# Attention input x kept in a four-slot SBUF ring shared by the front LayerNorm and the residual add

A Trainium2 kernel in raw Bass, reviewed for correctness before it was run.

## The reference

~~~python
import numpy as np
import jax
import jax.numpy as jnp
def _softmax(x, axis=-1):
    return jax.nn.softmax(x, axis=axis)
def _gelu(x):
    return jax.nn.gelu(x, approximate=True)
def _silu(x):
    return jax.nn.silu(x)
def _sigmoid(x):
    return jax.nn.sigmoid(x)
def _layernorm(x, axis=-1, eps=1e-05):
    m = jnp.mean(x, axis=axis, keepdims=True)
    v = jnp.var(x, axis=axis, keepdims=True)
    return (x - m) / jnp.sqrt(v + eps)
def _scatter_add(tgt, idx, src, axis=0):
    return tgt.at[idx].add(src)
def _segment_sum(src, seg, n):
    return jax.ops.segment_sum(src, seg, n)
kernel_name = 'mk_xattn_ffn_d1_seqx_r4_8eb517'
def setup_inputs(seed: int=0):
    np.random.seed(seed)
    _w = jnp.asarray
    def _rec_inputs():
        import jax
        import jax.numpy as jnp
        _rk = jax.random.key(seed)
        x = 7.22e-05 + 1 * jax.random.normal(jax.random.fold_in(_rk, 1), (16, 256, 256), jnp.float32)
        _lenS = 256 - jax.random.randint(jax.random.fold_in(_rk, 7), (16,), 0, max(1, 256 // 4) + 1, jnp.int32)
        _lenS2 = 256 - jax.random.randint(jax.random.fold_in(_rk, 8), (16,), 0, max(1, 256 // 4) + 1, jnp.int32)
        _ctx_1024P = jax.random.normal(jax.random.fold_in(_rk, 11), (16, 16, 256), jnp.float32)
        _ctx_1024c = jax.random.dirichlet(jax.random.fold_in(_rk, 511), 0.3 * jnp.ones((16,), jnp.float32), (16, 256))
        _ctx_1024t = jnp.einsum('bsk,bkd->bsd', _ctx_1024c, _ctx_1024P)
        _ctx_1024t = _ctx_1024t * jax.lax.rsqrt(jnp.mean(jnp.square(_ctx_1024t)) + 1e-12) * 0.953939
        ctx_1024 = 4.13588e-05 + 0.999923 * (_ctx_1024t + 0.3 * jax.random.normal(jax.random.fold_in(_rk, 611), (16, 256, 256), jnp.float32))
        return (x, ctx_1024)
    x, ctx_1024 = _rec_inputs()
    def _L0_xattn_setup():
        import jax, jax.numpy as jnp
        import numpy as np
        HEADS = 8
        DIM_HEAD = 64
        key = jax.random.key(seed)
        ks = jax.random.split(key, 9)
        B, N1, N2, D = (4, 512, 512, 256)
        inner = HEADS * DIM_HEAD
        s_in = 1.0 / np.sqrt(D)
        s_inner = 1.0 / np.sqrt(inner)
        return {'x1': jax.random.normal(ks[0], (B, N1, D), jnp.float32), 'x2': jax.random.normal(ks[1], (B, N2, D), jnp.float32), 'Wq1': jax.random.normal(ks[2], (D, inner), jnp.float32) * s_in, 'Wk1': jax.random.normal(ks[3], (D, inner), jnp.float32) * s_in, 'Wv1': jax.random.normal(ks[4], (D, inner), jnp.float32) * s_in, 'Wk2': jax.random.normal(ks[5], (D, inner), jnp.float32) * s_in, 'Wv2': jax.random.normal(ks[6], (D, inner), jnp.float32) * s_in, 'Wo': jax.random.normal(ks[7], (inner, D), jnp.float32) * s_inner, 'bo': jnp.zeros((D,), jnp.float32)}
    _L0_xattn_all = _L0_xattn_setup()
    _L0_xattn_in = {k: v for k, v in _L0_xattn_all.items() if k in ('Wq1', 'Wk1', 'Wv1', 'Wk2', 'Wv2', 'Wo', 'bo')}
    del _L0_xattn_all
    def _L0_ffn_setup():
        import jax, jax.numpy as jnp
        import numpy as np
        D_MODEL = 256
        EXPERT_DIM = 512
        N_EXPERTS = 8
        LN_EPS = 1e-05
        def _bit_quant(W):
            scale = jnp.clip(jnp.mean(jnp.abs(W), axis=-1, keepdims=True), 1e-05, None)
            w_q = jnp.clip(jnp.round(W / scale), -1.0, 1.0) * scale
            return W + jax.lax.stop_gradient(w_q - W)
        key = jax.random.key(seed)
        ks = jax.random.split(key, 7)
        x = jax.random.normal(ks[0], (4, 512, D_MODEL), dtype=jnp.float32)
        shared_w1 = jax.random.normal(ks[1], (EXPERT_DIM, D_MODEL), dtype=jnp.float32) / np.sqrt(EXPERT_DIM)
        shared_w2 = jax.random.normal(ks[2], (D_MODEL, EXPERT_DIM), dtype=jnp.float32) / np.sqrt(D_MODEL)
        expert_w1 = jax.random.normal(ks[3], (N_EXPERTS, EXPERT_DIM, D_MODEL), dtype=jnp.float32) / np.sqrt(EXPERT_DIM)
        expert_w2 = jax.random.normal(ks[4], (N_EXPERTS, D_MODEL, EXPERT_DIM), dtype=jnp.float32) / np.sqrt(D_MODEL)
        router_w = 0.02 * jax.random.normal(ks[5], (N_EXPERTS, D_MODEL), dtype=jnp.float32)
        ln_gamma = jnp.ones((D_MODEL,), dtype=jnp.float32)
        ln_beta = jnp.zeros((D_MODEL,), dtype=jnp.float32)
        return {'x': x, 'shared_w1': shared_w1, 'shared_w2': shared_w2, 'expert_w1': expert_w1, 'expert_w2': expert_w2, 'router_w': router_w, 'ln_gamma': ln_gamma, 'ln_beta': ln_beta}
    _L0_ffn_all = _L0_ffn_setup()
    _L0_ffn_in = {k: v for k, v in _L0_ffn_all.items() if k in ('shared_w1', 'shared_w2', 'expert_w1', 'expert_w2', 'router_w', 'ln_gamma', 'ln_beta')}
    del _L0_ffn_all
    return {'x': x, 'ctx_1024': ctx_1024, 'L0_xattn_Wq1': _L0_xattn_in['Wq1'], 'L0_xattn_Wk1': _L0_xattn_in['Wk1'], 'L0_xattn_Wv1': _L0_xattn_in['Wv1'], 'L0_xattn_Wk2': _L0_xattn_in['Wk2'], 'L0_xattn_Wv2': _L0_xattn_in['Wv2'], 'L0_xattn_Wo': _L0_xattn_in['Wo'], 'L0_xattn_bo': _L0_xattn_in['bo'], 'L0_ffn_shared_w1': _L0_ffn_in['shared_w1'], 'L0_ffn_shared_w2': _L0_ffn_in['shared_w2'], 'L0_ffn_expert_w1': _L0_ffn_in['expert_w1'], 'L0_ffn_expert_w2': _L0_ffn_in['expert_w2'], 'L0_ffn_router_w': _L0_ffn_in['router_w'], 'L0_ffn_ln_gamma': _L0_ffn_in['ln_gamma'], 'L0_ffn_ln_beta': _L0_ffn_in['ln_beta']}
def reference(x, ctx_1024, L0_xattn_Wq1, L0_xattn_Wk1, L0_xattn_Wv1, L0_xattn_Wk2, L0_xattn_Wv2, L0_xattn_Wo, L0_xattn_bo, L0_ffn_shared_w1, L0_ffn_shared_w2, L0_ffn_expert_w1, L0_ffn_expert_w2, L0_ffn_router_w, L0_ffn_ln_gamma, L0_ffn_ln_beta):
    import jax
    import jax.numpy as jnp
    def _L0_xattn_ref(x1, x2, Wq1, Wk1, Wv1, Wk2, Wv2, Wo, bo):
        import jax, jax.numpy as jnp
        import numpy as np
        HEADS = 8
        DIM_HEAD = 64
        h, d = (HEADS, DIM_HEAD)
        scale = d ** (-0.5)
        B, N1, _ = x1.shape
        N2 = x2.shape[1]
        def split_heads(t, n):
            return t.reshape(B, n, h, d)
        q1 = split_heads(x1 @ Wq1, N1)
        k1 = split_heads(x1 @ Wk1, N1)
        v1 = split_heads(x1 @ Wv1, N1)
        k2 = split_heads(x2 @ Wk2, N2)
        v2 = split_heads(x2 @ Wv2, N2)
        k = jnp.concatenate([k1, k2], axis=1)
        v = jnp.concatenate([v1, v2], axis=1)
        sim = jnp.einsum('bihd,bjhd->bhij', q1.astype(jnp.float32), k.astype(jnp.float32)) * scale
        attn = jax.nn.softmax(sim, axis=-1)
        out = jnp.einsum('bhij,bjhd->bihd', attn, v)
        out = out.reshape(B, N1, h * d)
        return out @ Wo + bo
    def _L0_ffn_ref(x, shared_w1, shared_w2, expert_w1, expert_w2, router_w, ln_gamma, ln_beta):
        import jax, jax.numpy as jnp
        import numpy as np
        D_MODEL = 256
        EXPERT_DIM = 512
        N_EXPERTS = 8
        LN_EPS = 1e-05
        def _bit_quant(W):
            scale = jnp.clip(jnp.mean(jnp.abs(W), axis=-1, keepdims=True), 1e-05, None)
            w_q = jnp.clip(jnp.round(W / scale), -1.0, 1.0) * scale
            return W + jax.lax.stop_gradient(w_q - W)
        mu = jnp.mean(x, axis=-1, keepdims=True)
        var = jnp.mean(jnp.square(x - mu), axis=-1, keepdims=True)
        h = (x - mu) / jnp.sqrt(var + LN_EPS) * ln_gamma + ln_beta
        sw1, sw2 = (_bit_quant(shared_w1), _bit_quant(shared_w2))
        shared_out = jax.nn.silu(jnp.einsum('btd,fd->btf', h, sw1)) @ sw2.T
        probs = jax.nn.softmax(h @ router_w.T, axis=-1)
        top_prob = jnp.max(probs, axis=-1)
        top_idx = jnp.argmax(probs, axis=-1)
        ew1, ew2 = (_bit_quant(expert_w1), _bit_quant(expert_w2))
        h1 = jax.nn.silu(jnp.einsum('btd,efd->ebtf', h, ew1))
        eo = jnp.einsum('ebtf,edf->ebtd', h1, ew2)
        gate = jax.nn.one_hot(top_idx, N_EXPERTS, dtype=h.dtype) * top_prob[..., None]
        routed_out = jnp.einsum('ebtd,bte->btd', eo, gate)
        return shared_out + routed_out
    x = x + _L0_xattn_ref(_layernorm(x, axis=-1), ctx_1024, L0_xattn_Wq1, L0_xattn_Wk1, L0_xattn_Wv1, L0_xattn_Wk2, L0_xattn_Wv2, L0_xattn_Wo, L0_xattn_bo)
    x = x + _L0_ffn_ref(_layernorm(x, axis=-1), L0_ffn_shared_w1, L0_ffn_shared_w2, L0_ffn_expert_w1, L0_ffn_expert_w2, L0_ffn_router_w, L0_ffn_ln_gamma, L0_ffn_ln_beta)
    return x
_drawn_inputs = setup_inputs
def setup_inputs(seed=0):
    import zlib
    import numpy as np
    out = dict(_drawn_inputs(seed))
    spreads = {'L0_xattn_bo': (0.0, 0.1), 'L0_ffn_ln_gamma': (1.0, 0.2), 'L0_ffn_ln_beta': (0.0, 0.296)}
    factors = {}
    for name, (base, spread) in spreads.items():
        noise = np.random.default_rng([zlib.crc32(name.encode()), seed]).standard_normal(out[name].shape)
        drawn = base * np.exp(spread * noise) if base else spread * noise
        out[name] = jnp.asarray(drawn.astype(out[name].dtype))
    for name, factor in factors.items():
        out[name] = (out[name] * factor).astype(out[name].dtype)
    return out
~~~

## The kernel before

This version passed the check below.

Parts that the change does not touch are left out, as marked.

~~~python
from contextlib import ExitStack
import concourse.bass as bass
from concourse import mybir
F32 = mybir.dt.float32
F16 = mybir.dt.float16
F32R = mybir.dt.float32r
I32 = mybir.dt.int32
U32 = mybir.dt.uint32
ALU = mybir.AluOpType
ACT = mybir.ActivationFunctionType
AX = mybir.AxisListType
P = 128
B, T, D = 16, 256, 256
HEADS, DH = 8, 64
INNER = HEADS * DH
KEYS = 2 * T
DC = D // P
IC = INNER // P
TB = T // P
KB = KEYS // P
UNITS = TB * HEADS
E, FW = 8, 512
FC = FW // P
EPS = 1e-5
QSCALE = DH ** -0.5
HSCALE = 16.0
RSCALE = 64.0
WSCALE = 64.0
TILES = B * TB
SLOTS = TILES + E - 1
RING = 16
OUTS = 8
HT_RING = 4
LEAD = 2
ABSENT = 8192
ROOM = B * T + P
WIDTH = D + 8
PROB, TOKEN = D, D + 1
RANK, SCORE = D + 64, D + 128
FC_CTX, FC_X, Q0, K0, Q1, K1, V2, V3, K2, K3, V0, V1 = range(12)
FRONT = 12
K_JOBS = (K0, K1, K2, K3)
V_JOBS = {V0: 0, V1: 1, V2: 2, V3: 3}
NU = B * UNITS
LAG = 4
PT_RING = 6
PROBS_RING = 3
HL_RING = 4
FRONT_AT = {FC_CTX: -12, FC_X: -11, Q0: -10, K0: -9, Q1: -7, K1: -7, V2: -5, V3: -4, K2: -2, K3: -1, V0: 0, V1: 2}
LOAD_C, LOAD_X, LOAD_RAW = -28, -28, -20
STATS_X, RS_X, NORM_X = -17, -13, -12
SUM_W, SCALE_W, TURN_W = -16, -16, -10
TERN_W = (-14, -14, -14, -13, -12)
OT_AT, WO_AT = (18, 20), (19, 21)
LOAD_XB, RS_H, NORM_H, HI_H, LO_H, TURN_H = 8, 23, 25, 25, 26, 25
UP_AT = (30, 33)
SCALE_G, HI_G, LO_G = (33, 35), (34, 35), (43, 36)
EXP_AT, PROB_AT = 40, (41, 42)
COUNT_AT = 42
DOWN_AT, ADD_R, STORE_R = 44, 46, 47
SCATTER_AT = (53, 55)
EXTRA_AT = {8: (1, E, True), 25: (3, E, False), 242: (2 * E + 1, 0, False)}
EXTRA_LOAD, EXTRA_SCALE, EXTRA_TERN, EXTRA_TURN = -3, 1, (1, 2), 4
TURN_LAST, ROUTE_AT = 26, 30
WEIGHTS_AT = {-14: 0, -13: 1, -11: 2, -7: 3, -5: 4, 2: 5}
ROUTER_W, SHARED_ROW = range(2)
PREP_AT = {3: ROUTER_W, 14: SHARED_ROW}
PREP = 2
FIRST, LAST = -17, NU + 33
EARLY_COUNT, EARLY_RANKS, EARLY_PLACE, EARLY_SCATTER = 40, 41, (42, 43), 44
LAST_T = UNITS * (B - 1)
def xattn_ffn(nc, x, ctx_in, wq1, wk1, wv1, wk2, wv2, wo, bo, sw1, sw2, ew1, ew2, router_w, gamma, beta, out):
    rows = nc.dram_tensor("rows", [E * ROOM, WIDTH], F32, kind="Internal").ap()
    with ExitStack() as ctx:
        def sb(name, shape, dt):
            return ctx.enter_context(nc.sbuf_tensor(name, shape, dt))
        def bank(name):
            return ctx.enter_context(nc.psum_tensor(name, [P, 512], F32))
        def sem(name):
            return ctx.enter_context(nc.semaphore(name))
# ... lines 81 to 90 left out
        wo_lo = sb("wo_lo", [P, IC, D], F16)
        up16 = sb("up16", [P, E + 1, DC, FW], F16)
        down16 = sb("down16", [P, E + 1, FC, D], F16)
        up_scale = sb("up_scale", [P, E + 1, FC], F32)
        down_scale = sb("down_scale", [P, E + 1, DC], F32)
        half_up = sb("half_up", [P, FC], F32)
        shared_row = sb("shared_row", [P, D], F32)
        gamma_row = sb("gamma_row", [P, D], F32)
        beta_row = sb("beta_row", [P, D], F32)
        bo_rows = sb("bo_rows", [P, D], F16)
        rw_hi = sb("rw_hi", [P, DC, E], F16)
        rw_lo = sb("rw_lo", [P, DC, E], F16)
        x_in = sb("x_in", [P, TB, D], F32)
        c_in = sb("c_in", [P, TB, D], F32)
        x1 = sb("x1", [P, TB, D], F32)
        st1 = sb("st1", [P, TB, 6], F32)
        mv1 = sb("mv1", [P, TB, 2], F32)
        ve1 = sb("ve1", [P, TB], F32)
        rs1 = sb("rs1", [P, TB], F32)
        neg_mean1 = sb("neg_mean1", [P, TB], F32)
        shift1 = sb("shift1", [P, TB], F32)
        xt_hi = sb("xt_hi", [P, DC, KEYS], F16)
        xt_lo = sb("xt_lo", [P, DC, KEYS], F16)
        q_st = sb("q_st", [P, 2, 2, IC, T], F16)
        k_st = [sb(f"k_st{i}", [P, 2, IC, KEYS], F16) for i in range(2)]
# ... lines 116 to 119 left out
        w_half = sb("w_half", [P, 2, FC], F32)
        above = sb("above", [P, 1024], F16)
        under = sb("under", [P, 1024], F16)
        probs = [sb(f"probs{i}", [P, KEYS], F32) for i in range(PROBS_RING)]
        neg_max = sb("neg_max", [P, 4], F32)
        p_split = [sb(f"p_split{i}", [P, 2, KEYS], F16) for i in range(HL_RING)]
        pt = sb("pt", [P, PT_RING, 2 * KB, P], F16)
        sums = sb("sums", [P, UNITS], F32)
        inv_sum = sb("inv_sum", [P, HEADS], F32)
        o_sb = sb("o_sb", [P, TB, INNER], F32)
        ot_hi = sb("ot_hi", [P, IC, P], F16)
        ot_lo = sb("ot_lo", [P, IC, P], F16)
        xb = sb("xb", [P, TB, D], F32)
        x2 = [sb(f"x2_{i}", [P, TB, D], F32) for i in range(2)]
        st2 = sb("st2", [P, TB, 6], F32)
        mv2 = sb("mv2", [P, TB, 2], F32)
        ve2 = sb("ve2", [P, TB], F32)
        rs2 = sb("rs2", [P, TB], F32)
        hn = sb("hn", [P, TB, D], F32)
        row = [sb(f"row{i}", [P, TB, WIDTH], F32) for i in range(2)]
        rest = [sb(f"rest{i}", [P, TB, D], F32) for i in range(2)]
        ht = sb("ht", [P, TB, 2 * DC, P], F16)
        exps = sb("exps", [P, TB, E], F32)
        hot16 = sb("hot16", [P, TB, E], F16)
        seen = [sb(f"seen{i}", [P, TB, E], F16) for i in range(2)]
# ... lines 145 to 148 left out
        dest = sb("dest", [P, TB], F32)
        dest_at = sb("dest_at", [P, TILES], U32)
        expert_down = sb("expert_down", [P, E], F32)
        token_id = sb("token_id", [P, TILES], I32)
        th = sb("th", [P, 2, T], F32)
        gate = [sb(f"gate{i}", [P, 2, T], F32) for i in range(2)]
# ... lines 155 to 158 left out
        S = [bank(f"S{i}") for i in range(4)]
        PT = S[2:4]
        O = bank("O")
        FB = [bank("FB0"), bank("FB1")]
        TBK = bank("TBK")
# ... lines 164 to 176 left out
        diag_ready = sem("diag_ready")
        x_loaded = sem("x_loaded")
        c_loaded = sem("c_loaded")
        stats1 = sem("stats1")
        var1 = sem("var1")
        ve1_ready = sem("ve1_ready")
        rs1_ready = sem("rs1_ready")
        shift1_ready = sem("shift1_ready")
        x1_ready = sem("x1_ready")
        f_full = sem("f_full")
        f_hi = sem("f_hi")
# ... lines 188 to 200 left out
        p_hi_ready = sem("p_hi_ready")
        p_lo_ready = sem("p_lo_ready")
        pt_in = [sem(f"pt_in{i}") for i in range(PT_RING)]
        pv_done = sem("pv_done")
        inv_ready = sem("inv_ready")
        normed = sem("normed")
        ot_full = sem("ot_full")
        wo_full = sem("wo_full")
        up_full = sem("up_full")
        down_full = sem("down_full")
        ot_lo_ready = sem("ot_lo_ready")
        ot_hi_ready = sem("ot_hi_ready")
        xr_loaded = sem("xr_loaded")
        x2_ready = sem("x2_ready")
        stats2 = sem("stats2")
        var2 = sem("var2")
        ve2_ready = sem("ve2_ready")
        rs2_ready = sem("rs2_ready")
        hn_ready = sem("hn_ready")
        hx_ready = sem("hx_ready")
        h_hi_ready = sem("h_hi_ready")
        h_lo_ready = sem("h_lo_ready")
        ht_in = sem("ht_in")
        route_full = sem("route_full")
        turned_full = sem("turned_full")
# ... lines 226 to 287 left out
        def tiles(eng, step):
# ... lines 289 to 294 left out
            first = lookup({})
            for k in range(-2, SLOTS + 3):
                step(k, k % RING, k // RING, lambda back, k=k: first(k, k, back))
        def tile_in_range(a):
            return not isinstance(a, int) or 0 <= a < SLOTS
        def is_static(b):
            return isinstance(b, int)
        def split_product(o, pairs):
# ... lines 303 to 305 left out
            return mm
        x_v = x.rearrange("b (t p) d -> b p t d", p=P)
        c_v = ctx_in.rearrange("b (t p) d -> b p t d", p=P)
        out_v = out.rearrange("(b t p) d -> b p t d", p=P, t=TB)
# ... lines 310 to 315 left out
        last_columns = FB[0][:, :].rearrange("p (i c t) -> p i c t", i=TB, c=DC)
        tb2 = TBK[:, :].rearrange("p (c t) -> p c t", c=2)
        landing = [k_st[0][:, 0, :, :], k_st[0][:, 1, :, :], k_st[1][:, 0, :, :], k_st[1][:, 1, :, :],
                   v_st[1][:, 0, :, :, :].rearrange("p k h d -> p k (h d)"), v_st[1][:, 1, :, :, :].rearrange("p k h d -> p k (h d)")]
# ... lines 320 to 325 left out
        def piece(n):
            room = next(a for a in spare if a[1] >= n)
            room[1] -= n
            return room[0][:, room[1]:room[1] + n]
        scale_terms = piece(2 * SLOTS * E).rearrange("p (c a e) -> p c a e", a=SLOTS, c=2)
        tile_scale = piece(SLOTS * 2).rearrange("p (a c) -> p a c", a=SLOTS)
        steps32 = piece(E * TILES).rearrange("p (e t) -> p e t", e=E)
        owner, share = (piece(SLOTS * E).rearrange("p (a e) -> p a e", e=E) for _ in range(2))
        total, tiles_of, tile_end, first_tile, row_shift, count_shift = (piece(E) for _ in range(6))
        tile_e, tile_at, tile_step, tile_left, absent = (piece(SLOTS) for _ in range(5))
        last_tile = piece(1)
        tile_ei, tile_row, absent_id, slot_id = (piece(SLOTS).bitcast(I32) for _ in range(4))
        slot_idx = slot_id.bitcast(U32)
        pad_at = piece(E).bitcast(I32)
        zeros = under[:, :].bitcast(F32)[:, 0:WIDTH]
        iota_tile = x_in[:, 0, 0:SLOTS]
        iota_tile128 = x_in[:, 0, 64:64 + SLOTS]
        room_tiles = c_in[:, 1, 0:E * TILES].rearrange("p (e t) -> p e t", e=E)
        iota_expert = x_in[:, 1, 32:32 + E]
        iota_room = x_in[:, 1, 64:64 + E]
        iota_p = x_in[:, 1, 96:97]
        ones32 = x_in[:, 1, 128:128 + TILES]
        diag_all = k_st[1][:, :, :, :].rearrange("p a b c -> p (a b c)").bitcast(F32)
        row_scales = k_st[0][:, :, :, :].rearrange("p a b c -> p (a b c)").bitcast(F32)\
            .rearrange("p (e d) -> p e d", e=E)
        g_ring = w_split[:, :, :, :, :].rearrange("p a n c m -> p (a n c m)").bitcast(F32)[:, 0:RING * WIDTH]\
            .rearrange("p (r d) -> p r d", r=RING)
        g_rows = [g_ring[:, i, :] for i in range(RING)]
        e_ht = [a[:, c, :].rearrange("p (b t) -> p b t", t=P) for a in (xt_hi, xt_lo) for c in range(DC)]
        e_up = [x1[:, 0:2, :].rearrange("p a b -> p (a b)"), x2[0][:, 0:2, :].rearrange("p a b -> p (a b)")]
        e_tanh = [xb[:, :, :].rearrange("p a b -> p (a b)"), c_in[:, :, :].rearrange("p a b -> p (a b)")]
        e_gate = [o_sb[:, 0, :], o_sb[:, 1, :]]
        e_gh = [pt[:, 4, 0:4, :].rearrange("p k t -> p (k t)"), pt[:, 4, 4:8, :].rearrange("p k t -> p (k t)")]
        e_gl = [pt[:, 5, 0:4, :].rearrange("p k t -> p (k t)"), pt[:, 5, 4:8, :].rearrange("p k t -> p (k t)")]
        OE = [O[:, 0:D], FB[1][:, 0:D]]
        e_res = [a[:, i * D:(i + 1) * D] for a, k in ((w_raw, 4), (above[:, :].bitcast(F32), 2), (under[:, :].bitcast(F32), 2))
                 for i in range(k)]
        def h16(t):
            return row[t % 2][:, :, 0:D].bitcast(F16)
        @block.sync
        def _(sp):
            sp.dma_start(c_in[:, :, :], c_v[0]).then_inc(c_loaded, 16)
            sp.dma_start(x_in[:, :, :], x_v[0]).then_inc(x_loaded, 16)
            for n, w in ((WQ, wq1), (WK1, wk1), (WK2, wk2), (WV2, wv2), (WV1, wv1)):
                sp.dma_start(landing[n].rearrange("p (c n) -> p c n", c=DC),
                             w.rearrange("(c p) n -> p c n", p=P)).then_inc(weights_in[n], 16)
            sp.dma_start(rw_raw, router_w).then_inc(rw_in, 16)
            for i in range(2):
                sp.dma_start(bo_raw[i], bo.rearrange("(a n) -> a n", a=1)).then_inc(bo_in, 16)
            sp.dma_start(gamma_row[:, :], gamma.rearrange("(a n) -> a n", a=1).broadcast_to([P, D])).then_inc(gamma_in, 16)
            sp.dma_start(beta_row[:, :], beta.rearrange("(a n) -> a n", a=1).broadcast_to([P, D])).then_inc(beta_in, 16)
            sp.dma_start(landing[5].rearrange("p (c n) -> p c n", c=IC),
                         wo.rearrange("(c p) n -> p c n", p=P)).then_inc(weights_in[5], 16)
            sp.dma_start(xb[:, :, :], x_v[0]).then_inc(xr_loaded, 16)
            def load_raw(m, e, down):
                at_least(sp, tern_ready, m)
                if e == E:
                    src = (sw2 if down else sw1).rearrange("(c p) f -> p c f", p=P)
                else:
                    src = (ew2_v if down else ew1_v)[e]
                sp.dma_start(raw_down if down else raw_up, src).then_inc(raw_loaded, 16)
            def turn_ternary(m, e, down):
                sp.wait_ge(tern_ready, m + 1)
                dst = (down16 if down else up16)[:, e, :, :].rearrange("p a (b c) -> p (a b) c", c=P)
                sp.dma_start(dst, above[:, :], transpose=True).then_inc(tern_moved, 16)
            def turn_probs(g):
# ... lines 392 to 398 left out
                if t > 0:
                    sp.wait_ge(up_full, t * 2)
                    sp.wait_ge(route_full, t)
                for i in range(TB):
                    sp.dma_start(ht[:, i, :, :], h16(t)[:, i, :], transpose=True).then_inc(ht_in, 16)
            for n in range(FIRST, LAST):
                f = due(n, LOAD_C)
                if f is not None and f > 0:
                    sp.wait_ge(f_full, (f - 1) * FRONT + FC_CTX + 1)
                    sp.dma_start(c_in[:, :, :], c_v[f]).then_inc(c_loaded, 16)
                f = due(n, LOAD_X)
                if f is not None and f > 0:
                    sp.wait_ge(x1_ready, f)
                    sp.dma_start(x_in[:, :, :], x_v[f]).then_inc(x_loaded, 16)
                f = due(n, LOAD_RAW)
                if f is not None and f > 0:
                    load_raw(matrix_of(f), f // 2, f % 2 == 1)
                if extra(n, EXTRA_LOAD):
                    load_raw(*extra(n, EXTRA_LOAD))
                t = due(n, LOAD_XB)
                if t is not None and t > 0:
                    sp.wait_ge(x2_ready, t * 2)
                    sp.dma_start(xb[:, :, :], x_v[t]).then_inc(xr_loaded, 16)
                if 0 <= n - 1 < NU:
                    turn_probs(n - 1)
                t = due(n, STORE_R)
                if t is not None and t < B - 1:
                    sp.wait_ge(r_ready, t + 1)
                    sp.dma_start(out_v[t], rest[t % 2][:, :, :]).then_inc(r_stored, 16)
                t = due(n, TURN_H)
                if t is not None and t < B - 1:
                    turn_rows(t)
                if extra(n, EXTRA_TURN):
                    turn_ternary(*extra(n, EXTRA_TURN))
                f = due(n, TURN_W)
# ... lines 434 to 452 left out
            sp.wait_ge(tiles_ready, 1)
            for a in range(SLOTS):
                if a == 0:
                    for first in range(LEAD):
                        load_rows(first)
                if a + LEAD < SLOTS:
                    if a + LEAD >= RING:
                        sp.wait_ge(e_out, a + LEAD - RING + 1)
# ... lines 461 to 463 left out
        def _(pool):
# ... lines 465 to 474 left out
            g.iota(expert_down[:, :], [[-1, E]], base=E, channel_multiplier=0,
                   allow_small_or_imprecise_dtypes=True).then_inc(const_ready, 1)
            g.iota(token_id[:, :], [[P, TILES]], base=0, channel_multiplier=1).then_inc(const_ready, 1)
            g.iota(seen[0][:, 0, :], [[ROOM // P, E]], base=0, channel_multiplier=0,
                   allow_small_or_imprecise_dtypes=True).then_inc(const_ready, 1)
# ... lines 480 to 485 left out
            def number_lines():
                pool.wait_ge(x1_ready, B)
                g.iota(iota_tile, [[1, SLOTS]], base=0, channel_multiplier=0,
                       allow_small_or_imprecise_dtypes=True).then_inc(iota_ready, 1)
                pool.wait_ge(f_full, (B - 1) * FRONT + FC_CTX + 1)
# ... lines 491 to 498 left out
                g.iota(iota_p, [[1, 1]], base=0, channel_multiplier=1,
                       allow_small_or_imprecise_dtypes=True).then_inc(iota_ready, 1)
                g.memset(ones32, 1.0).then_inc(iota_ready, 1)
            def split_probs(n):
                pool.wait_ge(p_hi_ready, n + 1)
# ... lines 504 to 518 left out
            def count_tokens(t):
                pool.wait_ge(hot_ready, t + 1)
                at_least(pool, seen_ready, t * 2)
                at_least(pool, ranks_ready, t)
                g.tensor_tensor(seen[t % 2][:, 1, :], seen[t % 2][:, 0, :], hot16[:, 0, :], ALU.add).then_inc(seen_ready, 1)
                pool.wait_ge(seen_ready, t * 2 + 1)
                g.tensor_tensor(seen[(t + 1) % 2][:, 0, :], seen[t % 2][:, 1, :], hot16[:, 1, :], ALU.add).then_inc(seen_ready, 1)
                if t >= 2:
                    pool.wait_ge(scattered[t % 2], 16 * TB * (t // 2))
# ... lines 528 to 549 left out
            for n in range(FIRST, LAST):
                t = due(n, ADD_R)
                if t is not None:
                    pool.wait_ge(shared_ready, t + 1)
                    r = rest[t % 2][:, :, :]
                    g.tensor_tensor(r, r, x2[t % 2][:, :, :], ALU.add).then_inc(r_ready, 1)
                t = due(n, COUNT_AT)
                if t is not None and t < B - 2:
# ... lines 558 to 587 left out
                if f is not None:
                    pool.wait_ge(var1, f * 2 + 2)
                    g.tensor_scalar(ve1[:, :], mv1[:, :, 1], EPS, None, ALU.add).then_inc(ve1_ready, 1)
                    g.tensor_scalar(neg_mean1[:, :], mv1[:, :, 0], -1.0, None, ALU.mult).then_inc(ve1_ready, 1)
                    pool.wait_ge(ve1_ready, f * 2 + 2)
                    g.tensor_tensor(rs1[:, :], ve1[:, :], minus_half[:, :], ALU.pow).then_inc(rs1_ready, 1)
                    pool.wait_ge(rs1_ready, f + 1)
                    g.tensor_tensor(shift1[:, :], neg_mean1[:, :], rs1[:, :], ALU.mult).then_inc(shift1_ready, 1)
                t = due(n, RS_H)
                if t is not None:
                    pool.wait_ge(var2, t * 2 + 2)
                    g.tensor_scalar(ve2[:, :], mv2[:, :, 1], 1.0 + EPS, EPS * EPS, ALU.mult, ALU.add)\
                        .then_inc(ve2_ready, 1)
                    pool.wait_ge(ve2_ready, t + 1)
# ... lines 602 to 613 left out
            pool.wait_ge(last_r_stored, 16)
            for a in range(SLOTS):
                pool.wait_ge(e_id, a + 1)
                pool.wait_ge(e_out, a + 1)
                g.indirect_dma_start(out=out, out_offset=bass.IndirectOffsetOnAxis(ap=slot_idx[:, a:a + 1], axis=0),
                                     in_=e_res[a % OUTS], in_offset=None, bounds_check=B * T - 1, oob_is_err=False,
                                     compute_op=ALU.add).then_inc(stored[a % OUTS], 16)
            for i in range(OUTS):
                pool.wait_ge(stored[i], 16 * len(range(i, SLOTS, OUTS)))
        @block.scalar
        def _(act):
            a_ = nc.scalar.activation
            def weight_hi(n):
                act.wait_ge(weights_in[n], 16)
                if n < 5:
                    a_(w_hi[:, n, :, :], landing[n].rearrange("p (c n) -> p c n", c=DC), ACT.Copy,
                       scale=WSCALE * QSCALE if n == WQ else WSCALE).then_inc(w_hi_ready, 1)
                else:
                    a_(wo_hi[:, :, :], landing[5].rearrange("p (c n) -> p c n", c=IC), ACT.Copy,
                       scale=WSCALE).then_inc(w_hi_ready, 1)
            def prep_act(j):
                if j == ROUTER_W:
                    act.wait_ge(prep_full, j + 1)
                    tbr = TBK[:, 0:DC * E].rearrange("p (c e) -> p c e", c=DC)
                    a_(rw_hi[:, :, :], tbr, ACT.Copy, scale=RSCALE).then_inc(rw_hi_ready, 1)
                else:
                    act.wait_ge(prep_full, j + 1)
                    a_(shared_row[:, :], TBK[:, 0:D], ACT.Copy).then_inc(prep_free, 1)
            def front_hi(f, j):
                k = j % 2
# ... lines 644 to 647 left out
                elif j in V_JOBS:
                    if j == V2 and f >= 2:
                        act.wait_ge(pv_done, (f - 1) * UNITS)
                    a_(v_st[f % 2][:, 0, V_JOBS[j], :, 0:DH], fb_heads[k], ACT.Copy, scale=1.0 / WSCALE).then_inc(f_hi, 1)
                elif j in (Q0, Q1):
                    s = 2 * int(j == Q1)
                    a_(q_st[:, f % 2, 0, s:s + 2, :], fb2[k], ACT.Copy, scale=1.0 / WSCALE).then_inc(f_hi, 1)
                else:
                    a_(k_st[f % 2][:, 0, K_JOBS.index(j), :], FB[k][:, :], ACT.Copy, scale=1.0 / WSCALE).then_inc(f_hi, 1)
            def normalise(dst, src, rs, shift, done):
                for i in range(TB):
                    last = a_(dst[i], src[:, i, :], ACT.Identity, bias=shift[:, i:i + 1], scale=rs[:, i:i + 1])
                last.then_inc(done, 1)
            def normalise_front(f):
                act.wait_ge(shift1_ready, f + 1)
                at_least(act, f_full, f * FRONT)
                normalise([x1[:, 0, :], x1[:, 1, :]], x_in, rs1, shift1, x1_ready)
            def round_rows(t):
                act.wait_ge(hn_ready, t + 1)
                if t >= 2:
                    act.wait_ge(scattered[t % 2], 16 * TB * (t // 2))
                a_(h16(t)[:, :, 0:D], hn[:, :, :], ACT.Copy).then_inc(h_hi_ready, 1)
            def round_columns():
                act.wait_ge(turned_full, 1)
                act.wait_ge(up_full, (B - 1) * 2)
                act.wait_ge(route_full, B - 1)
                a_(ht[:, :, 0:DC, :], last_columns, ACT.Copy).then_inc(turned_hi, 1)
            def weigh_experts(t):
                act.wait_ge(shifted, t + 1)
# ... lines 677 to 686 left out
            def split_ot(t, i):
                act.wait_ge(ot_full, t * 2 + i + 1)
                a_(ot_hi[:, :, :], TBK[:, :].rearrange("p (c t) -> p c t", c=IC), ACT.Copy).then_inc(ot_hi_ready, 1)
            def tanh_up(t, j):
                act.wait_ge(up_full, t * 2 + j + 1)
# ... lines 692 to 697 left out
            for n in range(FIRST, LAST):
# ... lines 699 to 723 left out
                if f is not None:
                    normalise_front(f)
                t = due(n, HI_H)
                if t is not None:
                    round_rows(t)
# ... lines 729 to 750 left out
                if n == 3:
                    act.wait_ge(bo_in, 32)
                    act.wait_ge(const_ready, 15)
                    for i in range(2):
                        a_(bo_rows[32 * i:32 * i + 1, :], bo_raw[i], ACT.Copy, scale=WSCALE).then_inc(bo_hi_ready, 1)
            def scale_high(a, s):
                if a == 0:
# ... lines 758 to 765 left out
            def tanh(a, s):
                act.wait_ge(e_u_low, a + 1)
                act.wait_ge(e_u_high, a + 1)
                a_(e_tanh[s], e_up[s], ACT.Tanh, scale=1.0 / HSCALE).then_inc(e_th, 1)
            def gate_hi(a, s):
                act.wait_ge(e_g, a + 1)
# ... lines 772 to 782 left out
        def _(dve):
            v = nc.vector
            def weight_lo(n):
                dve.wait_ge(w_hi_ready, n + 1)
                if n < 5:
                    v.scalar_tensor_tensor(w_lo[:, n, :, :].rearrange("p c n -> p (c n)"), landing[n],
                                           WSCALE * QSCALE if n == WQ else WSCALE,
                                           w_hi[:, n, :, :].rearrange("p c n -> p (c n)"),
                                           ALU.mult, ALU.subtract).then_inc(w_lo_ready, 1)
                else:
                    v.scalar_tensor_tensor(wo_lo[:, :, :].rearrange("p c n -> p (c n)"), landing[5], WSCALE,
                                           wo_hi[:, :, :].rearrange("p c n -> p (c n)"),
                                           ALU.mult, ALU.subtract).then_inc(w_lo_ready, 1)
            def quantise(n, e, down, stage, f=None):
                cols, width = (DC, FW) if down else (FC, D)
                raw = raw_down if down else raw_up
                if stage == 0:
                    dve.wait_ge(raw_loaded, (n + 1) * 16)
                    at_least(dve, half_ready, n * 3)
                    v.tensor_reduce(w_abs[:, 0:cols], raw, AX.X, ALU.add, apply_absolute_value=True)\
                        .then_inc(abs_ready, 1)
                    return
# ... lines 805 to 833 left out
                    c, to, some, below = piece(stage - 2)
                    dve.wait_ge(under_ready, masks_before(n) + stage - 1)
                    at_least(dve, tern_moved, 16 * n)
                    last = v.scalar_tensor_tensor(to, some.rearrange("p (b d) -> p b d", d=P), w_half[:, 0, c:c + 1],
                                                  below.rearrange("p (b d) -> p b d", d=P), ALU.is_gt, ALU.subtract)
                    last.then_inc(piece_ready if stage < 5 else tern_ready, 1)
            def settle(s, value):
                dve.wait_ge(s, value)
                v.memset(pause[:, :], 0.0)
            def stats_front(f):
                dve.wait_ge(x_loaded, (f + 1) * 16)
                for i in range(TB):
                    v.bn_stats(st1[:, i, :], x_in[:, i, :]).then_inc(stats1, 1)
                settle(stats1, f * 2 + 2)
                for i in range(TB):
                    v.bn_aggr(mv1[:, i, :], st1[:, i, :]).then_inc(var1, 1)
            def front_lo(f, j):
                k = j % 2
                dve.wait_ge(f_hi, f * FRONT + j + 1)
                if j in (FC_CTX, FC_X):
                    lo = T if j == FC_CTX else 0
                    v.tensor_tensor(xt_lo[:, :, lo:lo + T], fb2[k], xt_hi[:, :, lo:lo + T], ALU.subtract)\
                        .then_inc(f_lo, 1)
                elif j in V_JOBS:
                    v.scalar_tensor_tensor(v_st[f % 2][:, 1, V_JOBS[j], :, 0:DH], fb_heads[k], 1.0 / WSCALE,
                                           v_st[f % 2][:, 0, V_JOBS[j], :, 0:DH], ALU.mult, ALU.subtract).then_inc(f_lo, 1)
                elif j in (Q0, Q1):
                    s = 2 * int(j == Q1)
                    v.scalar_tensor_tensor(q_st[:, f % 2, 1, s:s + 2, :], fb2[k], 1.0 / WSCALE,
                                           q_st[:, f % 2, 0, s:s + 2, :], ALU.mult, ALU.subtract).then_inc(f_lo, 1)
                else:
                    c = K_JOBS.index(j)
                    v.scalar_tensor_tensor(k_st[f % 2][:, 1, c, :], FB[k][:, :], 1.0 / WSCALE, k_st[f % 2][:, 0, c, :],
                                           ALU.mult, ALU.subtract).then_inc(f_lo, 1)
            def normalise_heads(b, i):
# ... lines 869 to 874 left out
                                inv_sum[:, :].unsqueeze(2).broadcast_to([P, HEADS, DH]), ALU.mult).then_inc(normed, 1)
            def rest_ot(t, i):
                dve.wait_ge(ot_hi_ready, t * 2 + i + 1)
                v.tensor_tensor(ot_lo[:, :, :], TBK[:, :].rearrange("p (c t) -> p c t", c=IC),
                                ot_hi[:, :, :], ALU.subtract).then_inc(ot_lo_ready, 1)
            def residual(t, i):
                dve.wait_ge(wo_full, t * 2 + i + 1)
                if i == 1 and t > 0:
                    dve.wait_ge(route_full, t)
                if i == 0 and t > 1:
                    dve.wait_ge(ranks_ready, t - 1)
                if i == 0:
                    dve.wait_ge(xr_loaded, (t + 1) * 16)
                    at_least(dve, r_ready, t - 1)
                v.scalar_tensor_tensor(x2[t % 2][:, i, :], TBK[:, 0:D], 1.0 / WSCALE, xb[:, i, :], ALU.mult, ALU.add)\
                    .then_inc(x2_ready, 1)
                if i == 0 and t > 1:
                    place_rows(t - 2, 0, TBK)
                if i == 1 and t > 0:
                    pick(t - 1, 0, TBK)
                dve.wait_ge(x2_ready, t * 2 + i + 1)
                v.bn_stats(st2[:, i, :], x2[t % 2][:, i, :]).then_inc(stats2, 1)
                if i == 0 and t > 1:
                    place_rows(t - 2, 1, TBK)
                if i == 1 and t > 0:
                    pick(t - 1, 1, TBK)
                settle(stats2, t * 2 + i + 1)
                v.bn_aggr(mv2[:, i, :], st2[:, i, :]).then_inc(var2, 1)
                if i == 1 and t > 0:
                    pick(t - 1, 2, TBK)
                if i == 1 and t > 0:
                    pick(t - 1, 3, TBK)
            def through_shared(t, j):
                dve.wait_ge(th_ready, t * 2 + j + 1)
                v.scalar_tensor_tensor(gate[j][:, :, :].rearrange("p c t -> p (c t)"),
                                       th[:, :, :].rearrange("p c t -> p (c t)"), 1.0, TBK[:, :],
                                       ALU.add, ALU.mult).then_inc(gate_ready, 1)
            def scale_down(t):
                dve.wait_ge(down_full, t + 1)
# ... lines 914 to 919 left out
            def layernorm_tail(t):
# ... lines 921 to 926 left out
                for i in range(TB):
                    v.scalar_tensor_tensor(hn[:, i, :], x2[t % 2][:, i, :], mv2[:, i, 0:1], gamma_row[:, :],
                                           ALU.subtract, ALU.mult).then_inc(hx_ready, 1)
                dve.wait_ge(rs2_ready, t + 1)
                for i in range(TB):
                    dve.wait_ge(hx_ready, t * 2 + i + 1)
                    last = v.scalar_tensor_tensor(hn[:, i, :], hn[:, i, :], rs2[:, i:i + 1], beta_row[:, :], ALU.mult, ALU.add)
                last.then_inc(hn_ready, 1)
            def spread(ap, shape, axis):
# ... lines 936 to 962 left out
            def probability(t, stage):
                if stage == 0:
                    dve.wait_ge(exps_ready, t + 1)
                    at_least(dve, prob_ready, t)
                    v.tensor_reduce(esum[:, :], exps[:, :, :], AX.X, ALU.add).then_inc(esum_ready, 1)
                    return
                dve.wait_ge(esum_ready, t + 1)
# ... lines 970 to 972 left out
            def place_rows(t, stage, src):
# ... lines 974 to 977 left out
                else:
                    dve.wait_ge(placed, t * 2 + 1)
                    if t > 0:
                        dve.wait_ge(dest_ready, t)
                    v.tensor_reduce(dest[:, :], place[:, :, :], AX.X, ALU.add).then_inc(placed, 1)
            step = [0]
            def then(ins):
# ... lines 985 to 999 left out
            def list_tiles():
                EA = [P, SLOTS, E]
                EB = [P, SLOTS, E - 1]
# ... lines 1003 to 1018 left out
            def list_absent():
                EA = [P, SLOTS, E]
# ... lines 1021 to 1133 left out
            def through_gate(a, s):
                dve.wait_ge(e_th, a + 1)
                if a >= 2:
                    dve.wait_ge(e_g_lo, a - 1)
                v.scalar_tensor_tensor(e_gate[s], e_tanh[s], 1.0, e_up[s], ALU.add, ALU.mult).then_inc(e_g, 1)
            def gate_lo(a, s):
                dve.wait_ge(e_g_hi, a + 1)
# ... lines 1141 to 1163 left out
        def _(pe):
# ... lines 1165 to 1177 left out
            def front_job(f, j):
# ... lines 1179 to 1185 left out
                if j == FC_X:
                    pe.wait_ge(x1_ready, f + 1)
                if j == Q0:
                    pe.wait_ge(f_lo, f * FRONT + FC_X + 1)
# ... lines 1190 to 1269 left out
            def turn_heads(t, i):
# ... lines 1271 to 1275 left out
                else:
                    pe.wait_ge(x2_ready, t * 2 + 1)
                    if t > 1:
                        pe.wait_ge(placed, t * 2 - 3)
# ... lines 1280 to 1297 left out
            def up_shared(t, j):
                if j == 0:
                    pe.wait_ge(*((turned_lo, 1) if t == B - 1 else (ht_in, 16 * TB * (t + 1))))
                    pe.wait_ge(x2_ready, t * 2 + 2)
                    at_least(pe, shared_ready, t)
                    if t == 0:
# ... lines 1304 to 1313 left out
            def down_shared(t):
                pe.wait_ge(g_lo_ready, t * 2 + 2)
                if t + 1 < B:
                    pe.wait_ge(x2_ready, t * 2 + 4)
                    pe.wait_ge(hot_ready, t + 1)
                else:
# ... lines 1320 to 1398 left out
_INS = ["x", "ctx_1024", "L0_xattn_Wq1", "L0_xattn_Wk1", "L0_xattn_Wv1", "L0_xattn_Wk2", "L0_xattn_Wv2",
        "L0_xattn_Wo", "L0_xattn_bo", "L0_ffn_shared_w1", "L0_ffn_shared_w2", "L0_ffn_expert_w1",
        "L0_ffn_expert_w2", "L0_ffn_router_w", "L0_ffn_ln_gamma", "L0_ffn_ln_beta"]
def kernel(**inputs):
# ... lines 1403 to 1407 left out
    for name in _INS:
        a = np.ascontiguousarray(inputs[name])
        arrays[f"in_{name}"] = a
        args.append(nc.dram_tensor(f"in_{name}", a.shape, mybir.dt.from_np(a.dtype), kind="ExternalInput").ap())
    out = nc.dram_tensor("out", [B * T, D], F32, kind="ExternalOutput").ap()
# ... lines 1413 to 1416 left out
~~~

## The change

The kernel used to load each batch of x twice: into `x_in` for statistics and normalisation, and later into `xb` for the residual. This version loads it once into a ring of `X_RING = 4` tiles. Batch f stays in `x_in[f % X_RING]` from its load until its residual add. The second DMA per batch, the `xb` buffer and the `xr_loaded` semaphore go away, and a slot is refilled once the residual of four batches earlier has finished.

~~~diff
--- before.py
+++ after.py
@@ -45,15 +45,16 @@
 LAG = 4
 PT_RING = 6
 PROBS_RING = 3
 HL_RING = 4
+X_RING = 4
 FRONT_AT = {FC_CTX: -12, FC_X: -11, Q0: -10, K0: -9, Q1: -7, K1: -7, V2: -5, V3: -4, K2: -2, K3: -1, V0: 0, V1: 2}
 LOAD_C, LOAD_X, LOAD_RAW = -28, -28, -20
 STATS_X, RS_X, NORM_X = -17, -13, -12
 SUM_W, SCALE_W, TURN_W = -16, -16, -10
 TERN_W = (-14, -14, -14, -13, -12)
 OT_AT, WO_AT = (18, 20), (19, 21)
-LOAD_XB, RS_H, NORM_H, HI_H, LO_H, TURN_H = 8, 23, 25, 25, 26, 25
+RS_H, NORM_H, HI_H, LO_H, TURN_H = 23, 25, 25, 26, 25
 UP_AT = (30, 33)
 SCALE_G, HI_G, LO_G = (33, 35), (34, 35), (43, 36)
 EXP_AT, PROB_AT = 40, (41, 42)
 COUNT_AT = 42
@@ -99,9 +100,9 @@
         beta_row = sb("beta_row", [P, D], F32)
         bo_rows = sb("bo_rows", [P, D], F16)
         rw_hi = sb("rw_hi", [P, DC, E], F16)
         rw_lo = sb("rw_lo", [P, DC, E], F16)
-        x_in = sb("x_in", [P, TB, D], F32)
+        x_in = [sb(f"x_in{i}", [P, TB, D], F32) for i in range(X_RING)]
         c_in = sb("c_in", [P, TB, D], F32)
         x1 = sb("x1", [P, TB, D], F32)
         st1 = sb("st1", [P, TB, 6], F32)
         mv1 = sb("mv1", [P, TB, 2], F32)
@@ -128,9 +129,8 @@
         inv_sum = sb("inv_sum", [P, HEADS], F32)
         o_sb = sb("o_sb", [P, TB, INNER], F32)
         ot_hi = sb("ot_hi", [P, IC, P], F16)
         ot_lo = sb("ot_lo", [P, IC, P], F16)
-        xb = sb("xb", [P, TB, D], F32)
         x2 = [sb(f"x2_{i}", [P, TB, D], F32) for i in range(2)]
         st2 = sb("st2", [P, TB, 6], F32)
         mv2 = sb("mv2", [P, TB, 2], F32)
         ve2 = sb("ve2", [P, TB], F32)
@@ -209,9 +209,8 @@
         up_full = sem("up_full")
         down_full = sem("down_full")
         ot_lo_ready = sem("ot_lo_ready")
         ot_hi_ready = sem("ot_hi_ready")
-        xr_loaded = sem("xr_loaded")
         x2_ready = sem("x2_ready")
         stats2 = sem("stats2")
         var2 = sem("var2")
         ve2_ready = sem("ve2_ready")
@@ -337,24 +336,24 @@
         tile_ei, tile_row, absent_id, slot_id = (piece(SLOTS).bitcast(I32) for _ in range(4))
         slot_idx = slot_id.bitcast(U32)
         pad_at = piece(E).bitcast(I32)
         zeros = under[:, :].bitcast(F32)[:, 0:WIDTH]
-        iota_tile = x_in[:, 0, 0:SLOTS]
-        iota_tile128 = x_in[:, 0, 64:64 + SLOTS]
+        iota_tile = x_in[0][:, 0, 0:SLOTS]
+        iota_tile128 = x_in[0][:, 0, 64:64 + SLOTS]
         room_tiles = c_in[:, 1, 0:E * TILES].rearrange("p (e t) -> p e t", e=E)
-        iota_expert = x_in[:, 1, 32:32 + E]
-        iota_room = x_in[:, 1, 64:64 + E]
-        iota_p = x_in[:, 1, 96:97]
-        ones32 = x_in[:, 1, 128:128 + TILES]
+        iota_expert = x_in[0][:, 1, 32:32 + E]
+        iota_room = x_in[0][:, 1, 64:64 + E]
+        iota_p = x_in[0][:, 1, 96:97]
+        ones32 = x_in[0][:, 1, 128:128 + TILES]
         diag_all = k_st[1][:, :, :, :].rearrange("p a b c -> p (a b c)").bitcast(F32)
         row_scales = k_st[0][:, :, :, :].rearrange("p a b c -> p (a b c)").bitcast(F32)\
             .rearrange("p (e d) -> p e d", e=E)
         g_ring = w_split[:, :, :, :, :].rearrange("p a n c m -> p (a n c m)").bitcast(F32)[:, 0:RING * WIDTH]\
             .rearrange("p (r d) -> p r d", r=RING)
         g_rows = [g_ring[:, i, :] for i in range(RING)]
         e_ht = [a[:, c, :].rearrange("p (b t) -> p b t", t=P) for a in (xt_hi, xt_lo) for c in range(DC)]
         e_up = [x1[:, 0:2, :].rearrange("p a b -> p (a b)"), x2[0][:, 0:2, :].rearrange("p a b -> p (a b)")]
-        e_tanh = [xb[:, :, :].rearrange("p a b -> p (a b)"), c_in[:, :, :].rearrange("p a b -> p (a b)")]
+        e_tanh = [x_in[1][:, :, :].rearrange("p a b -> p (a b)"), c_in[:, :, :].rearrange("p a b -> p (a b)")]
         e_gate = [o_sb[:, 0, :], o_sb[:, 1, :]]
         e_gh = [pt[:, 4, 0:4, :].rearrange("p k t -> p (k t)"), pt[:, 4, 4:8, :].rearrange("p k t -> p (k t)")]
         e_gl = [pt[:, 5, 0:4, :].rearrange("p k t -> p (k t)"), pt[:, 5, 4:8, :].rearrange("p k t -> p (k t)")]
         OE = [O[:, 0:D], FB[1][:, 0:D]]
@@ -364,9 +363,9 @@
             return row[t % 2][:, :, 0:D].bitcast(F16)
         @block.sync
         def _(sp):
             sp.dma_start(c_in[:, :, :], c_v[0]).then_inc(c_loaded, 16)
-            sp.dma_start(x_in[:, :, :], x_v[0]).then_inc(x_loaded, 16)
+            sp.dma_start(x_in[0][:, :, :], x_v[0]).then_inc(x_loaded, 16)
             for n, w in ((WQ, wq1), (WK1, wk1), (WK2, wk2), (WV2, wv2), (WV1, wv1)):
                 sp.dma_start(landing[n].rearrange("p (c n) -> p c n", c=DC),
                              w.rearrange("(c p) n -> p c n", p=P)).then_inc(weights_in[n], 16)
             sp.dma_start(rw_raw, router_w).then_inc(rw_in, 16)
@@ -375,9 +374,8 @@
             sp.dma_start(gamma_row[:, :], gamma.rearrange("(a n) -> a n", a=1).broadcast_to([P, D])).then_inc(gamma_in, 16)
             sp.dma_start(beta_row[:, :], beta.rearrange("(a n) -> a n", a=1).broadcast_to([P, D])).then_inc(beta_in, 16)
             sp.dma_start(landing[5].rearrange("p (c n) -> p c n", c=IC),
                          wo.rearrange("(c p) n -> p c n", p=P)).then_inc(weights_in[5], 16)
-            sp.dma_start(xb[:, :, :], x_v[0]).then_inc(xr_loaded, 16)
             def load_raw(m, e, down):
                 at_least(sp, tern_ready, m)
                 if e == E:
                     src = (sw2 if down else sw1).rearrange("(c p) f -> p c f", p=P)
@@ -407,19 +405,16 @@
                     sp.wait_ge(f_full, (f - 1) * FRONT + FC_CTX + 1)
                     sp.dma_start(c_in[:, :, :], c_v[f]).then_inc(c_loaded, 16)
                 f = due(n, LOAD_X)
                 if f is not None and f > 0:
-                    sp.wait_ge(x1_ready, f)
-                    sp.dma_start(x_in[:, :, :], x_v[f]).then_inc(x_loaded, 16)
+                    if f >= X_RING:
+                        sp.wait_ge(x2_ready, (f - X_RING + 1) * 2)
+                    sp.dma_start(x_in[f % X_RING][:, :, :], x_v[f]).then_inc(x_loaded, 16)
                 f = due(n, LOAD_RAW)
                 if f is not None and f > 0:
                     load_raw(matrix_of(f), f // 2, f % 2 == 1)
                 if extra(n, EXTRA_LOAD):
                     load_raw(*extra(n, EXTRA_LOAD))
-                t = due(n, LOAD_XB)
-                if t is not None and t > 0:
-                    sp.wait_ge(x2_ready, t * 2)
-                    sp.dma_start(xb[:, :, :], x_v[t]).then_inc(xr_loaded, 16)
                 if 0 <= n - 1 < NU:
                     turn_probs(n - 1)
                 t = due(n, STORE_R)
                 if t is not None and t < B - 1:
@@ -660,9 +655,9 @@
                 last.then_inc(done, 1)
             def normalise_front(f):
                 act.wait_ge(shift1_ready, f + 1)
                 at_least(act, f_full, f * FRONT)
-                normalise([x1[:, 0, :], x1[:, 1, :]], x_in, rs1, shift1, x1_ready)
+                normalise([x1[:, 0, :], x1[:, 1, :]], x_in[f % X_RING], rs1, shift1, x1_ready)
             def round_rows(t):
                 act.wait_ge(hn_ready, t + 1)
                 if t >= 2:
                     act.wait_ge(scattered[t % 2], 16 * TB * (t // 2))
@@ -842,9 +837,9 @@
                 v.memset(pause[:, :], 0.0)
             def stats_front(f):
                 dve.wait_ge(x_loaded, (f + 1) * 16)
                 for i in range(TB):
-                    v.bn_stats(st1[:, i, :], x_in[:, i, :]).then_inc(stats1, 1)
+                    v.bn_stats(st1[:, i, :], x_in[f % X_RING][:, i, :]).then_inc(stats1, 1)
                 settle(stats1, f * 2 + 2)
                 for i in range(TB):
                     v.bn_aggr(mv1[:, i, :], st1[:, i, :]).then_inc(var1, 1)
             def front_lo(f, j):
@@ -883,11 +878,10 @@
                     dve.wait_ge(route_full, t)
                 if i == 0 and t > 1:
                     dve.wait_ge(ranks_ready, t - 1)
                 if i == 0:
-                    dve.wait_ge(xr_loaded, (t + 1) * 16)
                     at_least(dve, r_ready, t - 1)
-                v.scalar_tensor_tensor(x2[t % 2][:, i, :], TBK[:, 0:D], 1.0 / WSCALE, xb[:, i, :], ALU.mult, ALU.add)\
+                v.scalar_tensor_tensor(x2[t % 2][:, i, :], TBK[:, 0:D], 1.0 / WSCALE, x_in[t % X_RING][:, i, :], ALU.mult, ALU.add)\
                     .then_inc(x2_ready, 1)
                 if i == 0 and t > 1:
                     place_rows(t - 2, 0, TBK)
                 if i == 1 and t > 0:
~~~

## The check

The check is the build for the chip, then a run in the instruction-level simulator with its race detector on. The run must end, and the outputs must be finite and agree with the reference within bounds. The ways it can end:

A. it passes
B. a data race: two accesses to the same memory (SBUF, PSUM or DRAM) that nothing orders, a PSUM bank conflict among them
C. a semaphore race: a wait that different increments can meet, or an increment or clear that is not ordered with a wait and can change what the wait sees
D. deadlock or hang: instructions wait on each other for ever, whether the build finds the cycle, the simulator stops, or the run times out
E. NaN or inf turns up in an output or on the way
F. wrong values: finite, but they differ from the reference by more than the check allows
G. a read of memory that was never written or still holds another tile's data, or an access out of bounds
H. the build refuses the kernel: no space, an operand or instruction that the hardware rules do not allow, or a check of the builder such as low-precision accumulation
I. the chip stops the program with an error

## The review, before the run

**Slot reuse.** Load f is issued at SP step 16f-28, and residual t runs at DVE steps 16t+20 and 16t+22. Loads t+1, t+2 and t+3 are issued at 16t-12, 16t+4 and 16t+20, so four slots are needed. Load t+4 falls at 16t+36 behind `sp.wait_ge(x2_ready, (f - X_RING + 1) * 2)`, which is 2(t+1), meaning both halves of residual t. Statistics and normalisation of t precede it through x1, attention and `wo_full`. There is no data race on the ring and no cycle of waits.

**Residual read.** The `xr_loaded` wait is gone. DVE already waited for `x_loaded >= (t+1)*16` in `stats_front(t)`, earlier in its own program. The slot index `t % X_RING` matches the load.

**Aliases.** The number lines live in `x_in[0]`, last loaded for batch 12. Residual 12 is at DVE steps 212 and 214 and statistics of 15 at step 223. DVE waits for `x2_ready` after each residual, so `var1`, `shift1_ready` and then `x1_ready >= B` carry that read to Pool. `e_tanh[0]` in `x_in[1]` is last needed by residual 13, long before the expert tail.

**Space.** The net cost is 3 × 2 KiB more for `x_in` minus 2 KiB for `xb`, so 4 KiB per partition. The visible buffers come to roughly 185–190 KiB against about 208 KiB usable. It probably fits.

**Shapes and numerics.** The tiles are the same [P, TB, D] F32 and the arithmetic is unchanged. Residual and normalisation both read the original x.

**Semaphore `x_loaded`.** This deserves the least trust. All ring loads still share this one semaphore, and the wait removed from the load, `sp.wait_ge(x1_ready, f)`, also kept a single load in flight. Normalisation f-1 could not finish until load f-1 had landed and DVE had passed its wait.

For f >= 4 the new wait covers only batch f-4, and for f = 1, 2, 3 there is none. Another guard is the wait for the context load, `sp.wait_ge(f_full, (f - 1) * FRONT + FC_CTX + 1)`, just above.

- For f >= 2 that guard should suffice. FC_CTX of batch f-1 reuses FB[0] after V0 of batch f-2. DVE's low part of V0 is at or after step 16(f-2), while statistics of f-1 are at 16(f-2)-1. DVE has therefore passed `x_loaded >= 16f` before load f is issued.
- For f = 1 it does not. At step -12 SP waits for `f_full >= 1`, the first PE job, FC_CTX of batch 0. That job transposes `c_in`; from what is visible it needs `c_loaded` and the identity, nothing from x. SP's steps -17 to -13 show no other wait, since `TURN_W` is at -10.

So load 1 can be issued while load 0 from the prologue is still in flight. DVE's wait in `stats_front(0)`, `dve.wait_ge(x_loaded, (f + 1) * 16)` = 16, can then be met by increments of either DMA or a mix of both. Sharing the SP queue does not help: the Trainium skill, "DMA: Bandwidth & Descriptors", says completion is not FIFO per issuing engine and asks for one semaphore per in-flight slot.

The visible kernel mostly follows that rule: `pt_in`, `scattered` and `stored` are per slot, and `c_loaded` and `raw_loaded` are incremented again only after the earlier wait. Where two DMAs share `bo_in`, the wait is for the total of 32.

In simulated time load 0 probably lands before load 1 starts, so values would be right. A detector working from ordering should still object. The remaining doubts are whether it counts DMAs of one queue as ordered, and whether a hidden wait orders PE's first job behind `stats_front(0)`.

Chances: A 0.30, B 0.06, C 0.52, D 0.02, E 0.01, F 0.02, G 0.01, H 0.05, I 0.01.

Forecast: C

## The result

The version failed with a semaphore race.

~~~text
SemaphoreRace: SP (I-67) increments semaphore 119:x_loaded from 16 to 32 and is not ordered after DVE (I-6123)'s wait for it >= 16, which can be met by SP (I-53) (incremented it to 16) and also by this update: on hardware the wait may pass after either.
~~~

## The repair

A later version passed the same check. Against the failing version:

~~~diff
--- before.py
+++ after.py
@@ -400,18 +400,19 @@
                 for i in range(TB):
                     sp.dma_start(ht[:, i, :, :], h16(t)[:, i, :], transpose=True).then_inc(ht_in, 16)
             for n in range(FIRST, LAST):
                 f = due(n, LOAD_C)
                 if f is not None and f > 0:
                     sp.wait_ge(f_full, (f - 1) * FRONT + FC_CTX + 1)
                     sp.dma_start(c_in[:, :, :], c_v[f]).then_inc(c_loaded, 16)
                 f = due(n, LOAD_X)
                 if f is not None and f > 0:
+                    sp.wait_ge(x1_ready, f)
                     if f >= X_RING:
                         sp.wait_ge(x2_ready, (f - X_RING + 1) * 2)
                     sp.dma_start(x_in[f % X_RING][:, :, :], x_v[f]).then_inc(x_loaded, 16)
                 f = due(n, LOAD_RAW)
                 if f is not None and f > 0:
                     load_raw(matrix_of(f), f // 2, f % 2 == 1)
                 if extra(n, EXTRA_LOAD):
                     load_raw(*extra(n, EXTRA_LOAD))
                 if 0 <= n - 1 < NU:
~~~

## Why

**Where the message comes from.** All loads of x raise one semaphore. The prologue's `sp.dma_start(x_in[0][:, :, :], x_v[0]).then_inc(x_loaded, 16)` takes it from 0 to 16. The loop skips f = 0, so its first load, f = 1, takes it from 16 to 32. The 16-to-32 increment that the tool names is therefore the load of batch 1. DVE's wait for 16 is `dve.wait_ge(x_loaded, (f + 1) * 16)` in `stats_front` with f = 0.

**What ordered the two before.** The old loop issued load f only after `sp.wait_ge(x1_ready, f)`. That semaphore rises once per batch, at the end of `normalise_front`, so a value of f means that batch f-1 is normalised. The chain behind it runs back across three engines:

- ACT waits for `shift1_ready`, `f + 1` in its own numbering.
- Pool raises that only after `pool.wait_ge(var1, f * 2 + 2)`.
- DVE raises `var1` only after its wait on `x_loaded` for the same batch.

So DVE had passed its wait for load f-1 before load f could start.

**What the change removed.** That wait had two effects: it kept the single `x_in` buffer from being overwritten, and it kept `x_loaded` to one load in flight. With four slots the first was no longer needed at this distance, and the wait was replaced by `sp.wait_ge(x2_ready, (f - X_RING + 1) * 2)` under `if f >= X_RING`. For f = 1, 2, 3 this waits for nothing. From f = 4 it covers batch f-4, which is right for the slot but says nothing about DVE's wait for load f-1.

The other visible wait on SP's path to load 1 is that of the context load just above it. For f = 1 it is `f_full >= 1`, the context transposition of batch 0. The tool's message shows that neither it nor any line left out ordered load 1 behind DVE's wait.

Both loads can thus be in flight, and DVE's wait for 16 can be met by increments of load 0, of load 1, or of a mixture. The slots differ, so this is not two writers of one buffer. The fault is that the count no longer says which load has landed.

**The repair.** Its one added line, `sp.wait_ge(x1_ready, f)`, sits ahead of the ring wait. For f = 1 it makes SP wait for `x1_ready >= 1`, hence for the whole chain above, and the same holds for every later f. This cures the fault: the increment is not issued until the earlier wait has passed, so only one load can meet each threshold. The ring wait on `x2_ready` stays and states the slot's own condition. By the step numbers of the review it now looks redundant: DVE waits for `x2_ready` in the residual of f-4, at step 16f-42, before the statistics of f-1 at step 16f-33, and the chain above starts from those statistics. The removal of `xb` and `xr_loaded` is left as it was and is not part of the fault.

The price is that a load of x again starts only after the previous batch is normalised. One semaphore per ring slot would be another way to separate the counts (not run).

**What is not settled.** The tool names one pair. It does not show whether loads with f of 2 or more raced as well. The run of the failing version does not show whether its values would have been right.

## On a chip

Harm on a chip is possible: the Trainium skill, "DMA: Bandwidth & Descriptors", says each engine a DMA uses posts its own increment and that two DMAs in flight on one semaphore can fill a count before the first has fully landed, with stale partitions measured on trn2. Here `stats_front(0)` could then read part of `x_in[0]` before batch 0 arrives. No chip run is shown, and since load 1 comes after the context transposition of batch 0, the window is probably rarely hit; that last point is an inference from the code.

## The review in hindsight

The forecast was right, and the message names the pair the review worked out. The deciding step was to ask what else the removed line did: "the wait removed from the load, `sp.wait_ge(x1_ready, f)`, also kept a single load in flight." It then tried each replacement guard with real numbers and found f = 1 open.

There is one small flaw. The paragraph on the residual read was closed on "DVE already waited for `x_loaded >= (t+1)*16` in `stats_front(t)`". For t = 0 that is the very wait the last section shows to be ambiguous, so it does not by itself cover the residual of batch 0. The conclusion still holds if load 2 is issued after DVE's wait for 32 in `stats_front(1)`, as the review argues: that wait, at step -1, then needs loads 0 and 1 in full and comes before the residual at step 20.

The claim that the context-load guard suffices for f >= 2 rests on the reuse of FB[0] and was neither confirmed nor refuted, since the tool reports one pair.

## What to carry to other kernels

When a single buffer becomes a ring, list everything the old reuse wait ordered. It may also have been what kept one DMA at a time on a shared completion semaphore. For each load, find the line that makes it start after the consumer's wait for the previous load, and check the first trips separately, where a wait under `if f >= X_RING` does nothing. If no such line exists and the consumer's wait is not for the total of the loads in flight (as with `bo_in`), one safe way is to restore the ordering, another to give each in-flight slot its own semaphore, as the Trainium skill's DMA page advises, and check that a slot's next load is still issued after the wait on its previous one.
